# A change to a kernel

A Trainium2 kernel in Tile. Each change is traced through the code before it is run; then its result is given, and at the end why.

## The kernel

This version passes the check below.

~~~python
from contextlib import ExitStack
import concourse.bass as bass
import concourse.tile as tile
from concourse import mybir
from concourse._compat import with_exitstack
from concourse.masks import make_identity
F32 = mybir.dt.float32
F32R = mybir.dt.float32r
I32 = mybir.dt.int32
AF = mybir.ActivationFunctionType
ALU = mybir.AluOpType
AX = mybir.AxisListType
P = 128
EPS = 1e-5
@with_exitstack
def kernel_body(
    ctx: ExitStack,
    tc: tile.TileContext,
    x: bass.AP,
    Wq: bass.AP,
    Wk: bass.AP,
    Wv: bass.AP,
    Wg: bass.AP,
    Ws: bass.AP,
    Wo: bass.AP,
    g_norm: bass.AP,
    gate_w: bass.AP,
    up_w: bass.AP,
    down_w: bass.AP,
    gate_scale: bass.AP,
    up_scale: bass.AP,
    down_scale: bass.AP,
    out: bass.AP,
):
    nc = tc.nc
    B, T, D = x.shape
    DK = M = 64
    DV = 128
    H = Wq.shape[1] // DK
    FF = gate_w.shape[1]
    NT = T // P
    KC = D // P
    HG = 2
    NG = H // HG
    HM = HG * M
    HV = HG * DV
    TH = T // 2
    NH = NT * HG
    NFC = FF // P
    QSCALE = DK ** -0.5
    const = ctx.enter_context(tc.tile_pool(name="const", bufs=1))
    resid = ctx.enter_context(tc.tile_pool(name="resid", bufs=1))
    xpool = ctx.enter_context(tc.tile_pool(name="xpool", bufs=2))
    one = ctx.enter_context(tc.tile_pool(name="one", bufs=1))
    two = ctx.enter_context(tc.tile_pool(name="two", bufs=2))
    dram = ctx.enter_context(tc.tile_pool(name="dram", bufs=1, space=bass.MemoryType.DRAM))
    ps1 = ctx.enter_context(tc.tile_pool(name="ps1", bufs=1, space=bass.MemoryType.PSUM))
    ps2 = ctx.enter_context(tc.tile_pool(name="ps2", bufs=2, space=bass.MemoryType.PSUM))
    ps3 = ctx.enter_context(tc.tile_pool(name="ps3", bufs=3, space=bass.MemoryType.PSUM))
    turn = [0]
    def bank(name, n=None):
        if n is None:
            n = turn[0]
            turn[0] = (n + 1) % 3
        return ps1.tile([P, 512], F32, tag=f"bank{n}", name=name)
    ident = const.tile([P, P], F32, tag="ident", name="ident")
    make_identity(nc, ident)
    tri = const.tile([P, P], F32, tag="tri", name="tri")
    nc.gpsimd.memset(tri, 1.0)
    nc.gpsimd.affine_select(
        out=tri,
        in_=tri,
        compare_op=ALU.is_ge,
        fill=0.0,
        base=0,
        pattern=[[1, P]],
        channel_multiplier=-1,
    )
    mhalf = const.tile([P, NH], F32, tag="mhalf", name="mhalf")
    nc.gpsimd.memset(mhalf, -0.5)
    dsc = const.tile([P, D], F32, tag="dsc", name="dsc")
    NS = 2 * NFC + 1
    srow = const.tile([NS, P], F32, tag="srow", name="srow")
    scol = const.tile([P, NS], F32, tag="scol", name="scol")
    gwh = const.tile([P, 1], F32, tag="gwh", name="gwh")
    def load_scales():
        nc.gpsimd.dma_start(dsc, down_scale.partition_broadcast(P))
        nc.gpsimd.dma_start(srow[0:NFC, :], gate_scale.rearrange("(c p) -> c p", p=P))
        nc.gpsimd.dma_start(srow[NFC : 2 * NFC, :], up_scale.rearrange("(c p) -> c p", p=P))
        nc.gpsimd.dma_start(srow[2 * NFC : NS, :], g_norm.rearrange("(c p) -> c p", p=P))
    def scale_columns():
        pt = bank("ps_scol")
        nc.tensor.transpose(pt[:, :NS], srow, ident[:NS, :NS])
        nc.vector.tensor_copy(scol, pt[:, :NS])
        nc.vector.tensor_scalar_mul(gwh, scol[:, 2 * NFC : NS], 0.5)
    DELTA = 2.0 ** -12
    UNDER = 1.0 - 2.0 ** -13
    MATRICES = {"s": (Ws, HM), "k": (Wk, HM), "q": (Wq, HM), "v": (Wv, 2 * HV), "g": (Wg, HV)}
    wt = {}
    split = {}
    wo = {}
    work = []
    def other():
        if work:
            work.pop(0)[1]()
    def need(key):
        while any(name == key for name, _ in work):
            other()
    RAW = 1024
    raw, to_fetch = [], []
    for g in range(NG):
        names = [nm for nm in MATRICES if nm != "v" or g % 2 == 1 or g == 0]
        for nm in names:
            n = g if nm != "v" else 0 if g == 0 else (g + 1) // 2
            if nm != "v" or n < NG // 2:
                parts = max(1, KC * MATRICES[nm][1] // RAW)
                to_fetch += [(nm, n, part, KC // parts) for part in range(parts)]
    fetched = [0]
    def fetch():
        if to_fetch:
            nm, g, part, chunks = to_fetch.pop(0)
            src, width = MATRICES[nm]
            tag = f"raw{fetched[0] % 2}"
            fetched[0] += 1
            w = one.tile([P, RAW], F32, tag=tag, name=f"raw_{nm}_{g}_{part}")[:, : chunks * width]
            rows = src[part * chunks * P : (part + 1) * chunks * P, g * width : (g + 1) * width]
            nc.sync.dma_start(
                w.rearrange("p (c n) -> p c n", c=chunks), rows.rearrange("(c p) n -> p c n", p=P)
            )
            raw.append(w)
    def load_matrix(nm, g, first):
        width = MATRICES[nm][1]
        w = one.tile([P, 3, KC * width], F32R, tag=f"w_{nm}", name=f"w_{nm}_{g}")
        wt[nm] = w
        if not first:
            nc.sync.dma_start(w.bitcast(F32), split[nm, g])
            return
        scale = QSCALE if nm == "q" else 1.0
        pieces = KC * width // 512
        def source(n):
            per = min(pieces, RAW // 512)
            return raw[n // per - done[0]][:, n % per * 512 : (n % per + 1) * 512]
        done = [0]
        def high(n):
            nc.scalar.mul(w[:, 0, n * 512 : (n + 1) * 512], source(n), UNDER * scale)
        def rest(n):
            cols = slice(n * 512, (n + 1) * 512)
            hi, lo = w[:, 0, cols].bitcast(F32), w[:, 1, cols].bitcast(F32)
            if scale == 1.0:
                nc.vector.tensor_tensor(w[:, 1, cols], source(n), hi, ALU.subtract)
            else:
                nc.vector.scalar_tensor_tensor(
                    w[:, 1, cols], source(n), scale, hi, ALU.mult, ALU.subtract
                )
            nc.vector.scalar_tensor_tensor(w[:, 2, cols], hi, DELTA, lo, ALU.mult, ALU.subtract)
            if (n + 1) * 512 % RAW == 0 or n + 1 == pieces:
                raw.pop(0)
                done[0] += 1
                fetch()
            if n + 1 == pieces:
                split[nm, g] = dram.tile(
                    [P, 3, KC * width], F32, tag=f"split_{nm}_{g}", name=f"split_{nm}_{g}"
                )
                nc.sync.dma_start(split[nm, g], w.bitcast(F32))
        def step(n):
            if n + 1 < pieces:
                high(n + 1)
            rest(n)
        work.append((nm, lambda: high(0)))
        work.extend((nm, lambda n=n: step(n)) for n in range(pieces))
    def load_wo(g):
        wo[g] = one.tile([P, HG, D], F32, tag="w_o", name=f"w_o_{g}")
        nc.sync.dma_start(wo[g], Wo[g * HV : (g + 1) * HV, :].rearrange("(c p) n -> p c n", p=P))
    x1 = [resid.tile([P, NT, D], F32, tag=f"x1_{b}", name=f"x1_{b}") for b in range(B)]
    xs = {}
    def layernorm(b, which, n_bank=None):
        src = x1[b]
        dst = [
            xpool.tile([P, KC, T], F32R, tag=f"xs{i}", name=f"xs{which}_{b}_{i}")
            for i in range(4 - which)
        ]
        xs[b] = dst
        stats = two.tile([P, NT, 6], F32, tag="stats", name=f"stats{which}_{b}")
        mv = two.tile([P, NT, 2], F32, tag="mv", name=f"mv{which}_{b}")
        rstd = two.tile([P, NT], F32, tag="rstd", name=f"rstd{which}_{b}")
        xn, pts = {}, {}
        def measure(n):
            nc.vector.bn_stats(stats[:, n, :], src[:, n, :])
            nc.vector.bn_aggr(mv[:, n, :], stats[:, n, :])
            nc.vector.tensor_scalar_add(rstd[:, n : n + 1], mv[:, n, 1:2], EPS)
            nc.gpsimd.tensor_tensor(rstd[:, n : n + 1], rstd[:, n : n + 1], mhalf[:, n : n + 1], ALU.pow)
        def normalise(n):
            xn[n] = two.tile([P, D], F32, tag="xn", name=f"xn{which}_{b}_{n}")
            nc.vector.tensor_scalar(
                xn[n], src[:, n, :], mv[:, n, 0:1], rstd[:, n : n + 1], ALU.subtract, ALU.mult
            )
        def transposes(n):
            pt = bank(f"ps_xn{which}_{b}_{n}", n_bank).rearrange("p (c t) -> p c t", c=KC)
            for c in range(KC):
                nc.tensor.transpose(pt[:, c, :], xn[n][:, c * P : (c + 1) * P], ident)
            hi = dst[0][:, :, n * P : (n + 1) * P]
            if which == 1:
                nc.scalar.mul(hi, pt, UNDER)
            else:
                nc.scalar.copy(hi, pt)
            pts[n] = pt
        def parts(n):
            cols = slice(n * P, (n + 1) * P)
            hi, lo = dst[0][:, :, cols].bitcast(F32), dst[1][:, :, cols]
            nc.vector.tensor_tensor(lo, pts[n], hi, ALU.subtract)
            if which == 1:
                nc.vector.scalar_tensor_tensor(
                    dst[2][:, :, cols], lo.bitcast(F32), -1.0 / DELTA, hi, ALU.mult, ALU.add
                )
                nc.scalar.mul(lo, lo.bitcast(F32), 1.0 / DELTA)
        steps = [lambda n=n: measure(n) for n in range(NT)]
        steps.insert(2, lambda: normalise(0))
        steps.insert(4, lambda: normalise(1))
        for n in range(NT):
            steps.append(lambda n=n: transposes(n))
            if n + 2 < NT:
                steps.append(lambda n=n: normalise(n + 2))
            steps.append(lambda n=n: parts(n))
        return steps
    steps = []
    def next_steps(count=1):
        for _ in range(min(count, len(steps))):
            steps.pop(0)()
    QMAX = 464.0
    BIG = 3.0e38
    rounded = [
        dram.tile([P, 3, D], F32, tag=f"rounded_{c}", name=f"rounded_{c}") for c in range(NFC)
    ]
    to_round = [(c, m) for c in range(NFC) for m in range(3)]
    staged = []
    def stage():
        if to_round:
            c, m = to_round.pop(0)
            cols = slice(c * P, (c + 1) * P)
            w = one.tile([P, D], F32, tag="raw0", name=f"qw_{c}_{m}")
            if m < 2:
                src = (gate_w, up_w)[m][:, cols].rearrange("(c p) n -> p c n", p=P)
                nc.sync.dma_start(w.rearrange("p (c n) -> p c n", n=P), src)
            else:
                nc.sync.dma_start(w, down_w[cols, :])
            staged.append((c, m, w))
    def quantize():
        got = {}
        def first():
            c, m, w = got["w"] = staged.pop(0)
            at = one.tile([P, 2, D], F32, tag="raw1", name=f"q_{c}_{m}")
            a, t = got["a"], got["t"] = at[:, 0, :], at[:, 1, :]
            nc.vector.tensor_scalar(t.bitcast(I32), w.bitcast(I32), 0x7FFFFFFF, None, ALU.bitwise_and)
            nc.vector.tensor_scalar(a.bitcast(I32), w.bitcast(I32), 0x7F800000, None, ALU.bitwise_and)
        def second():
            a, t = got["a"], got["t"]
            nc.vector.tensor_scalar(t, t, QMAX, BIG, ALU.is_gt, ALU.mult)
            nc.vector.scalar_tensor_tensor(a, a, 2.0 ** -6, t, ALU.max, ALU.max)
        def third():
            (c, m, w), a, t = got["w"], got["a"], got["t"]
            nc.vector.scalar_tensor_tensor(t, a, 1.5 * 2.0 ** 20, w, ALU.mult, ALU.add)
            nc.vector.scalar_tensor_tensor(w, a, -1.5 * 2.0 ** 20, t, ALU.mult, ALU.add)
            nc.sync.dma_start(rounded[c][:, m, :], w)
            stage()
        return [first, second, third]
    def products(nm, c, col0, low):
        width = MATRICES[nm][1]
        return wt[nm][:, low, c * width + col0 : c * width + col0 + P]
    class Projection:
        def __init__(self, nm, b, col0, name):
            self.nm, self.b, self.col0, self.name = nm, b, col0, name
        def main(self, to):
            self.p = ps3.tile([P, T], F32, tag="proj", name=f"ps_{self.name}")
            for i in range(2):
                for c in range(KC):
                    nc.tensor.matmul(
                        self.p, products(self.nm, c, self.col0, i), xs[self.b][i][:, c, :],
                        start=(i == 0 and c == 0), stop=(i == 1 and c == KC - 1),
                    )
            self.to = to
            nc.scalar.mul(to, self.p, 1.0 + DELTA)
        def mixed(self):
            self.m = ps3.tile([P, T], F32, tag="proj", name=f"ps_{self.name}_m")
            for c in range(KC):
                nc.tensor.matmul(
                    self.m, products(self.nm, c, self.col0, 2), xs[self.b][2][:, c, :],
                    start=(c == 0), stop=(c == KC - 1),
                )
            nc.vector.tensor_tensor(self.to, self.to, self.m, ALU.subtract)
    def project(nm, b, name, to):
        p = Projection(nm, b, 0, name)
        p.main(to)
        p.mixed()
    def project_v(b, n, name, to):
        p = ps3.tile([P, 2 * HV], F32, tag="proj", name=f"ps_{name}")
        m = ps3.tile([P, 2 * HV], F32, tag="proj", name=f"ps_{name}_m")
        for dst, which in ((p, (0, 1)), (m, (2,))):
            for i in which:
                for c in range(KC):
                    nc.tensor.matmul(
                        dst,
                        xs[b][i][:, c, n * P : (n + 1) * P],
                        wt["v"][:, i, c * 2 * HV : (c + 1) * 2 * HV],
                        start=(i == which[0] and c == 0),
                        stop=(i == which[-1] and c == KC - 1),
                    )
            if dst is p:
                nc.scalar.mul(to, p, 1.0 + DELTA)
        nc.vector.tensor_tensor(to, to, m, ALU.subtract)
    def transpose_4(src, name):
        pt = bank(name).rearrange("p (n t) -> p n t", n=NT)
        for n in range(NT):
            s = src[:, n, :] if len(src.shape) == 3 else src[:, n * P : (n + 1) * P]
            nc.tensor.transpose(pt[:, n, :], s, ident)
        return pt
    def diagonal_blocks(lT, rT, name):
        pa = [bank(f"ps_{name}_{h}").rearrange("p (n t) -> p n t", n=NT) for h in range(HG)]
        for n in range(NT):
            cols = slice(n * P, (n + 1) * P)
            for h in range(HG):
                rows = slice(h * M, (h + 1) * M)
                nc.tensor.matmul(pa[h][:, n, :], lT[rows, cols], rT[rows, cols], start=True, stop=True)
        blocks = []
        for h in range(HG):
            a = one.tile([P, NT, P], F32, tag=f"a{h}", name=f"{name}_{h}")
            nc.vector.tensor_tensor(a, pa[h], tri.unsqueeze(1).to_broadcast([P, NT, P]), ALU.mult)
            blocks.append(a)
        return blocks
    def states(left, right, right0, width, name):
        pt = bank(name)[:, : (NT - 1) * width].rearrange("p (n w) -> p n w", w=width)
        for n in range(NT - 1):
            for h in range(HG):
                nc.tensor.matmul(
                    pt[h * M : (h + 1) * M, n, :],
                    left[:, n, h * M : (h + 1) * M],
                    right[:, n, right0 + h * width : right0 + (h + 1) * width],
                    start=True,
                    stop=True,
                )
        return pt
    def add_up(state, pt):
        nc.vector.tensor_copy(state[:, 0, :], pt[:, 0, :])
        for n in range(1, NT - 1):
            nc.vector.tensor_tensor(state[:, n, :], pt[:, n, :], state[:, n - 1, :], ALU.add)
    both_v = {}
    class Heads:
        def __init__(self, g, b):
            self.u, self.g, self.b = f"{g}_{b}", g, b
            self.v0 = g % 2 * HV
        def slots(self):
            self.eT = one.tile([P, T], F32, tag="eT", name=f"eT_{self.u}")
            project("s", self.b, f"s_{self.u}", self.eT)
            nc.vector.tensor_scalar(self.eT, self.eT, 32.0, -32.0, ALU.min, ALU.max)
            nc.scalar.activation(self.eT, self.eT, AF.Exp)
            self.rzT = one.tile([P, T], F32, tag="rzT", name=f"rzT_{self.u}")
        def keys(self):
            self.kT = one.tile([P, T], F32, tag="kT", name=f"kT_{self.u}")
            project("k", self.b, f"k_{self.u}", self.kT)
        def queries(self):
            self.qT = one.tile([P, T], F32, tag="qT", name=f"qT_{self.u}")
            project("q", self.b, f"q_{self.u}", self.qT)
        def values(self, n):
            if n == 0:
                both_v[self.b] = two.tile([P, NT, 2 * HV], F32, tag="v", name=f"v_{self.u}")
            project_v(self.b, n, f"v_{self.u}_{n}", both_v[self.b][:, n, :])
        def running_sum(self, half):
            cols = slice(half * TH, (half + 1) * TH)
            first = 0.0 if half == 0 else self.rzT[:, TH - 1 : TH]
            nc.vector.tensor_tensor_scan(
                self.rzT[:, cols], self.eT[:, cols], self.eT[:, cols], first, ALU.add, ALU.max
            )
        def inverse(self, n):
            cols = slice(n * P, (n + 1) * P)
            nc.vector.reciprocal(self.rzT[:, cols], self.rzT[:, cols])
        def turn_e(self):
            pt = transpose_4(self.eT, f"ps_e_{self.u}")
            self.e = one.tile([P, NT, HM], F32, tag="e", name=f"e_{self.u}")
            nc.scalar.copy(self.e, pt)
        def turn_k(self):
            pt = transpose_4(self.kT, f"ps_kn_{self.u}")
            self.kn = one.tile([P, NT, HM], F32, tag="kn", name=f"kn_{self.u}")
            nc.scalar.copy(self.kn, pt)
        def key_states(self):
            pt = states(self.kn, self.e, 0, M, f"ps_sk_{self.u}")
            self.sk = one.tile([P, NT - 1, M], F32, tag="sk", name=f"sk_{self.u}")
            add_up(self.sk, pt)
        def query_key(self):
            self.a = diagonal_blocks(self.kT, self.qT, f"a_{self.u}")
        def slot_scores(self):
            pok = ps2.tile([P, T], F32, tag="acc", name=f"ps_ok_{self.u}")
            for n in range(1, NT):
                cols = slice(n * P, (n + 1) * P)
                for h in range(HG):
                    rows = slice(h * M, (h + 1) * M)
                    nc.tensor.matmul(
                        pok[rows, cols], self.sk[rows, n - 1, :], self.qT[rows, cols],
                        start=(n == 1), stop=False,
                    )
            for n in range(NT):
                for h in range(HG):
                    rows = slice(h * M, (h + 1) * M)
                    nc.tensor.matmul(
                        pok[rows, n * P : (n + 1) * P],
                        self.e[:, n, rows],
                        self.a[h][:, n, :],
                        start=False,
                        stop=(n == NT - 1),
                    )
            self.okT = one.tile([P, T], F32, tag="kn", name=f"okT_{self.u}")
            nc.vector.tensor_tensor(self.okT, pok, self.rzT, ALU.mult)
        def softmax(self):
            pt = transpose_4(self.okT, f"ps_okn_{self.u}")
            pt = pt.rearrange("p n (h m) -> p (n h) m", m=M)
            mx = two.tile([P, NH], F32, tag="mx", name=f"mx_{self.u}")
            nc.vector.tensor_reduce(mx, pt, AX.X, ALU.max)
            nc.vector.tensor_scalar_mul(mx, mx, -1.0)
            self.ok = one.tile([P, NH, M], F32, tag="ok", name=f"ok_{self.u}")
            self.sm = two.tile([P, NH], F32, tag="sm", name=f"sm_{self.u}")
            for j in range(NH):
                nc.scalar.activation(
                    self.ok[:, j, :], pt[:, j, :], AF.Exp, bias=mx[:, j : j + 1],
                    accum_out=self.sm[:, j : j + 1],
                )
        def value_states(self):
            pt = states(self.e, both_v[self.b], self.v0, DV, f"ps_sv_{self.u}")
            self.sv = one.tile([P, NT - 1, DV], F32, tag="sv", name=f"sv_{self.u}")
            add_up(self.sv, pt)
        def slot_weights(self):
            ok = self.ok.rearrange("p (n h) m -> p n (h m)", h=HG)
            pt = transpose_4(ok, f"ps_w_{self.u}")
            self.wT = one.tile([P, T], F32, tag="kn", name=f"wT_{self.u}")
            nc.vector.tensor_tensor(self.wT, pt.rearrange("p n t -> p (n t)"), self.rzT, ALU.mult)
            nc.vector.scalar_tensor_tensor(self.sm, self.sm, EPS, self.sm, ALU.mult, ALU.mult)
        def weight_slot(self):
            self.bb = diagonal_blocks(self.eT, self.wT, f"b_{self.u}")
        def read_out(self):
            po = [
                ps2.tile([P, NT, DV], F32, tag="acc", name=f"ps_ov_{self.u}_{h}") for h in range(HG)
            ]
            for n in range(1, NT):
                for h in range(HG):
                    rows = slice(h * M, (h + 1) * M)
                    nc.tensor.matmul(
                        po[h][:, n, :],
                        self.wT[rows, n * P : (n + 1) * P],
                        self.sv[rows, n - 1, :],
                        start=(n == 1),
                        stop=False,
                    )
            for h in range(HG):
                for n in range(NT):
                    nc.tensor.matmul(
                        po[h][:, n, :],
                        self.bb[h][:, n, :],
                        both_v[self.b][:, n, self.v0 + h * DV : self.v0 + (h + 1) * DV],
                        start=False,
                        stop=(n == NT - 1),
                    )
            self.og = one.tile([P, HG, NT, DV], F32, tag="og", name=f"og_{self.u}")
            rs = two.tile([P, HG, NT], F32, tag="rs", name=f"rs_{self.u}")
            for h in range(HG):
                for n in range(NT):
                    nc.scalar.activation(
                        self.og[:, h, n, :], po[h][:, n, :], AF.Square, accum_out=rs[:, h, n : n + 1]
                    )
            nc.vector.scalar_tensor_tensor(
                rs, rs, 1.0 / DV, self.sm.rearrange("p (n h) -> p h n", h=HG), ALU.mult, ALU.add
            )
            nc.gpsimd.tensor_tensor(rs, rs, mhalf.rearrange("p (h n) -> p h n", h=HG), ALU.pow)
            for h in range(HG):
                for n in range(NT):
                    nc.scalar.activation(
                        self.og[:, h, n, :], po[h][:, n, :], AF.Copy, scale=rs[:, h, n : n + 1]
                    )
        def gate_main(self, h):
            if h == 0:
                self.sg = one.tile([P, HG, T], F32, tag="sg", name=f"sg_{self.u}")
            self.pg = Projection("g", self.b, h * DV, f"g_{self.u}_{h}")
            self.pg.main(self.sg[:, h, :])
        def gate_mixed(self, h):
            self.pg.mixed()
        def gate_silu(self, h):
            th = one.tile([P, T], F32, tag="th", name=f"th_{self.u}_{h}")
            nc.scalar.activation(th, self.sg[:, h, :], AF.Tanh, scale=0.5)
            nc.vector.scalar_tensor_tensor(
                self.sg[:, h, :], th, 1.0, self.sg[:, h, :], ALU.add, ALU.mult
            )
        def turn_output(self, h):
            if h == 0:
                self.oT = one.tile([P, HG, T], F32, tag="oT", name=f"oT_{self.u}")
            pt = transpose_4(self.og[:, h], f"ps_oT_{self.u}_{h}")
            nc.vector.scalar_tensor_tensor(
                self.oT[:, h, :], pt.rearrange("p n t -> p (n t)"), gwh, self.sg[:, h, :],
                ALU.mult, ALU.mult,
            )
        def project_output(self, n):
            pp = ps3.tile([P, D], F32, tag="proj", name=f"ps_o_{self.u}_{n}")
            for h in range(HG):
                nc.tensor.matmul(
                    pp,
                    self.oT[:, h, n * P : (n + 1) * P],
                    wo[self.g][:, h, :],
                    start=(h == 0),
                    stop=(h == HG - 1),
                )
            to = x1[self.b][:, n, :]
            nc.vector.tensor_tensor(to, to, pp, ALU.add)
    def attention(g, b, before, load):
        X = Heads(g, b)
        even = g % 2 == 0
        def output(n):
            if before:
                before.project_output(n)
        need("s")
        X.slots()
        load("s")
        if before:
            before.turn_output(0)
        other()
        need("k")
        X.keys()
        X.running_sum(0)
        load("k")
        if before:
            before.turn_output(1)
        need("q")
        X.queries()
        X.running_sum(1)
        X.inverse(0)
        load("q")
        X.turn_e()
        X.inverse(1)
        X.turn_k()
        next_steps()
        if even:
            need("v")
            X.values(0)
        else:
            output(0)
        X.inverse(2)
        X.key_states()
        if even:
            X.values(1)
        other()
        X.query_key()
        X.inverse(3)
        next_steps()
        if even:
            X.values(2)
            X.values(3)
            load("v")
        else:
            output(1)
        other()
        X.slot_scores()
        next_steps()
        X.value_states()
        other()
        need("g")
        X.gate_main(0)
        X.softmax()
        X.gate_mixed(0)
        other()
        output(0 if even else 2)
        next_steps()
        X.gate_main(1)
        X.slot_weights()
        X.gate_silu(0)
        X.gate_mixed(1)
        load("g")
        if even:
            output(1)
            other()
            output(2)
        next_steps()
        X.weight_slot()
        other()
        X.gate_silu(1)
        output(3)
        load("o")
        next_steps()
        other()
        X.read_out()
        next_steps(2)
        other()
        other()
        return X
    PLACES = (
        ["w_s", "w_k", "w_q", "w_v", "w_v", "w_v", "w_v", "w_g", "w_g", "xs2", "v", "xs2"]
    )
    SHARED = {"w_v": 4, "w_g": 2}
    fw = {}
    shared = {}
    def load_ffn(c):
        tag = PLACES[c]
        if tag in SHARED:
            if tag not in shared:
                w = one.tile([P, SHARED[tag], 3, D], F32R, tag=tag, name=f"wf_{c}")
                shared[tag] = [w[:, i] for i in range(SHARED[tag])]
            w = shared[tag].pop(0)
        else:
            pool = {"xs2": xpool, "v": two}.get(tag, one)
            w = pool.tile([P, 3, D], F32R, tag=tag, name=f"wf_{c}")
        nc.sync.dma_start(w.bitcast(F32), rounded[c])
        fw[c] = [w[:, i, :] for i in range(3)]
    def project_split(w, b, name):
        pp = ps3.tile([P, T], F32, tag="proj", name=name)
        for c in range(KC):
            for k in range(2):
                nc.tensor.matmul(
                    pp,
                    w[:, c * P : (c + 1) * P],
                    xs[b][k][:, c, :],
                    start=(c == 0 and k == 0),
                    stop=(c == KC - 1 and k == 1),
                )
        return pp
    KEPT = 3
    def ffn_hidden(b, c):
        u = f"{b}_{c}"
        gs = scol[:, c : c + 1]
        us = scol[:, NFC + c : NFC + c + 1]
        pg = project_split(fw[c][0], b, f"ps_fg_{u}")
        act = one.tile([P, T], F32, tag=("th", "kn")[c % 2], name=f"act_{u}")
        nc.scalar.activation(act, pg, AF.Silu, scale=gs)
        pu = project_split(fw[c][1], b, f"ps_fu_{u}")
        h = one.tile([P, T], F32, tag=("a0", "a1")[c % 2], name=f"h_{u}")
        nc.vector.scalar_tensor_tensor(h, pu, us, act, ALU.mult, ALU.mult)
        at = c - NFC + KEPT if b == B - 1 else -1
        tag = ("sg", "og", "oT")[at] if at >= 0 else ("raw0", "raw1")[c % 2]
        both = one.tile([P, 2, T], F32R, tag=tag, name=f"both_{u}")
        hi, lo = both[:, 0, :], both[:, 1, :]
        nc.scalar.copy(hi, h)
        nc.vector.tensor_tensor(lo, h, hi.bitcast(F32), ALU.subtract)
        return hi, lo
    def ffn_down(b, chunks, sums):
        def end(n):
            y = two.tile([P, D], F32, tag="xn", name=f"y_{b}_{n}")
            nc.vector.tensor_tensor(y, sums[n], dsc, ALU.mult)
            nc.vector.tensor_tensor(x1[b][:, n, :], x1[b][:, n, :], y, ALU.add)
            nc.sync.dma_start(out[b, n * P : (n + 1) * P, :], x1[b][:, n, :])
        last = chunks[-1][0] == NFC - 1
        for n in (2, 3, 0, 1):
            for c, parts in chunks:
                for k in range(2):
                    nc.tensor.matmul(
                        sums[n],
                        parts[k][:, n * P : (n + 1) * P],
                        fw[c][2],
                        start=(c == 0 and k == 0),
                        stop=(c == NFC - 1 and k == 1),
                    )
            if last and n > 1:
                end(n)
        if last:
            for n in range(2):
                end(n)
    EVERY = {
        mybir.EngineType.PE,
        mybir.EngineType.DVE,
        mybir.EngineType.Activation,
        mybir.EngineType.Pool,
        mybir.EngineType.SP,
    }
    with tc.manual_schedule(engines=EVERY):
        blocks = x[0].rearrange("(n p) d -> p n d", p=P)
        for n in range(NT):
            (nc.scalar if n % 2 else nc.sync).dma_start(x1[0][:, n, :], blocks[:, n, :])
        fetch()
        fetch()
        for nm in MATRICES:
            load_matrix(nm, 0, True)
        load_wo(0)
        first = layernorm(0, 1)
        for i, step in enumerate(first):
            step()
            if i == 6:
                other()
        for b in range(1, B):
            nc.sync.dma_start(x1[b], x[b].rearrange("(n p) d -> p n d", p=P))
        load_scales()
        units = [(g, b) for b0 in range(0, B, 2) for g in range(NG) for b in (b0, b0 + 1)]
        before = None
        to_come = [3 * NFC]
        for i, (g, b) in enumerate(units):
            last = i + 1 == len(units)
            def load(nm):
                after = (i + 1 + 2 * (nm == "v")) // 2 * 2
                if nm == "o":
                    if b % 2 == 0 and i > 0:
                        load_wo(g)
                elif b % 2 == 1 and after < len(units):
                    n = units[after][0]
                    load_matrix(nm, n // 2 if nm == "v" else n, after < len(units) // 2)
            if i == 0 or (g, b) == (0, 2):
                steps += layernorm(b + 1, 1)
            elif (g, b) == (NG - 1, 1):
                steps += layernorm(2, 1)
            elif last:
                steps += layernorm(0, 2)
            if (g, b) == (0, 2):
                assert not to_fetch and not raw
                stage()
            if b > 1:
                for _ in range(min(2 if g == 0 else 3 if g % 2 else 2, to_come[0])):
                    work += [("round", f) for f in quantize()]
                    to_come[0] -= 1
            before = attention(g, b, before, load)
            next_steps(len(steps))
            if i == 0:
                scale_columns()
        while work:
            other()
        assert not to_round and not staged
        for c in range(NFC):
            load_ffn(c)
        prev, kept = None, []
        for b in range(B):
            for c in range(NFC):
                h = ffn_hidden(b, c)
                if b == 0 and 0 < c < 3:
                    before.turn_output(c - 1)
                if b == 0 and 2 < c < 3 + NT:
                    before.project_output(c - 3)
                if c == 1 and b + 1 < B:
                    steps += layernorm(b + 1, 2, 2)
                if prev is not None:
                    pb, pc, parts = prev
                    if pc == 0:
                        sums = [
                            ps2.tile([P, D], F32, tag="acc", name=f"ps_fd_{pb}_{n}") for n in range(2)
                        ]
                        sums += [bank(f"ps_fe_{pb}_{n}", n) for n in range(2)]
                    if pb == B - 1 and pc >= NFC - KEPT:
                        kept.append((pc, parts))
                    else:
                        ffn_down(pb, [(pc, parts)], sums)
                if c > 1:
                    next_steps(2)
                prev = (b, c, h)
        ffn_down(B - 1, kept + [(c, h)], sums)
_INS = [
    "L0_attn_hidden_states",
    "L0_attn_Wq",
    "L0_attn_Wk",
    "L0_attn_Wv",
    "L0_attn_Wg",
    "L0_attn_Ws",
    "L0_attn_Wo",
    "L0_attn_g_norm_weight",
    "L0_ffn_gate_w",
    "L0_ffn_up_w",
    "L0_ffn_down_w",
    "L0_ffn_gate_scale",
    "L0_ffn_up_scale",
    "L0_ffn_down_scale",
]
_OUTS = [((4, 512, 512), "float32")]
def kernel(**inputs):
    import numpy as _np
    import concourse.bacc as _bacc
    import concourse.tile as _tile
    from concourse import mybir as _mybir
    from concourse.bass_utils import run_bass_kernel_spmd as _run
    nc = _bacc.Bacc("TRN2", target_bir_lowering=False, num_devices=1)
    arrays, args = {}, []
    for name in _INS:
        a = _np.ascontiguousarray(inputs[name])
        arrays[f"in_{name}_dram"] = a
        args.append(nc.dram_tensor(f"in_{name}_dram", a.shape, _mybir.dt.from_np(a.dtype), kind="ExternalInput").ap())
    for i, (shape, dtype) in enumerate(_OUTS):
        dt = _mybir.dt.from_np(_np.dtype(dtype))
        args.append(nc.dram_tensor(f"out_{i}_dram", shape, dt, kind="ExternalOutput").ap())
    with _tile.TileContext(nc) as tc:
        kernel_body(tc, *args)
    r = _run(nc, [arrays], core_ids=[0])
    got = tuple(r.results[0][f"out_{i}_dram"] for i in range(len(_OUTS)))
    return got[0]
~~~

## The check

Each version is built for the chip and then run in the instruction-level simulator with its race detector on. The run must end, and the outputs must be finite and agree with the reference within bounds. A version can fail by a data race, a semaphore race, a deadlock, NaN or inf, wrong values, a read of memory that it has not written, or a refusal by the build. The simulator fills memory that was never written with NaN and refuses most reads of bytes that still belong to an earlier tile. Tile gives a tile its slot at its first write; tiles of one tag take their slots in the order in which the code first writes them, while other ready work may be reordered; a deadlock over slots is found when the kernel is built. The race detector takes semaphore waits and drains, with what follows from them, as order. Queue order serves between TensorE's matmuls and transposes, except in the row-tile case below; on another engine it does not order a compute instruction's write after an earlier compute instruction's read, whatever the distance. It also counts as data races, when nothing orders them, two engines on one PSUM bank and 32-partition quadrant, reads included; two matmuls from different row tiles of one tiling mode into one bank and quadrant; and two Pool instructions in which different Q7 cores both read or both write the same 16 partitions, the cores being counted from each operand's start partition. A wait on an engine's compute instruction covers its earlier compute instructions. Most reads of SBUF or PSUM bytes last written under another tensor's name are refused, padding included.

## Change 1, to the kernel above

~~~diff
--- before.py
+++ after.py
@@ -58,10 +58,19 @@
     ps2 = ctx.enter_context(tc.tile_pool(name="ps2", bufs=2, space=bass.MemoryType.PSUM))
     ps3 = ctx.enter_context(tc.tile_pool(name="ps3", bufs=3, space=bass.MemoryType.PSUM))
     turn = [0]
+    held = {}
+    def once(step):
+        left = [step]
+        def run():
+            if left:
+                left.pop()()
+        return run
     def bank(name, n=None):
         if n is None:
             n = turn[0]
             turn[0] = (n + 1) % 3
+        if n in held:
+            held.pop(n)()
         return ps1.tile([P, 512], F32, tag=f"bank{n}", name=name)
     ident = const.tile([P, P], F32, tag="ident", name="ident")
     make_identity(nc, ident)
@@ -78,11 +87,15 @@
     )
     mhalf = const.tile([P, NH], F32, tag="mhalf", name="mhalf")
     nc.gpsimd.memset(mhalf, -0.5)
+    QMAX = 464.0
+    limits = const.tile([P, 2], F32, tag="limits", name="limits")
+    nc.gpsimd.memset(limits[:, 0:1], -QMAX)
+    nc.gpsimd.memset(limits[:, 1:2], 2.0 ** -6)
     dsc = const.tile([P, D], F32, tag="dsc", name="dsc")
     NS = 2 * NFC + 1
     srow = const.tile([NS, P], F32, tag="srow", name="srow")
     scol = const.tile([P, NS], F32, tag="scol", name="scol")
-    gwh = const.tile([P, 1], F32, tag="gwh", name="gwh")
+    gw = scol[:, 2 * NFC : NS]
     def load_scales():
         nc.gpsimd.dma_start(dsc, down_scale.partition_broadcast(P))
         nc.gpsimd.dma_start(srow[0:NFC, :], gate_scale.rearrange("(c p) -> c p", p=P))
@@ -92,7 +105,6 @@
         pt = bank("ps_scol")
         nc.tensor.transpose(pt[:, :NS], srow, ident[:NS, :NS])
         nc.vector.tensor_copy(scol, pt[:, :NS])
-        nc.vector.tensor_scalar_mul(gwh, scol[:, 2 * NFC : NS], 0.5)
     DELTA = 2.0 ** -12
     UNDER = 1.0 - 2.0 ** -13
     MATRICES = {"s": (Ws, HM), "k": (Wk, HM), "q": (Wq, HM), "v": (Wv, 2 * HV), "g": (Wg, HV)}
@@ -171,6 +183,10 @@
     def load_wo(g):
         wo[g] = one.tile([P, HG, D], F32, tag="w_o", name=f"w_o_{g}")
         nc.sync.dma_start(wo[g], Wo[g * HV : (g + 1) * HV, :].rearrange("(c p) n -> p c n", p=P))
+    steps = []
+    def next_step():
+        if steps:
+            steps.pop(0)()
     x1 = [resid.tile([P, NT, D], F32, tag=f"x1_{b}", name=f"x1_{b}") for b in range(B)]
     xs = {}
     def layernorm(b, which, n_bank=None):
@@ -213,20 +229,36 @@
                     dst[2][:, :, cols], lo.bitcast(F32), -1.0 / DELTA, hi, ALU.mult, ALU.add
                 )
                 nc.scalar.mul(lo, lo.bitcast(F32), 1.0 / DELTA)
-        steps = [lambda n=n: measure(n) for n in range(NT)]
-        steps.insert(2, lambda: normalise(0))
-        steps.insert(4, lambda: normalise(1))
-        for n in range(NT):
-            steps.append(lambda n=n: transposes(n))
+        if (b, which) == (0, 1):
+            for n in range(NT):
+                measure(n)
+                if n > 0:
+                    normalise(n - 1)
+                    transposes(n - 1)
+                if n > 1:
+                    parts(n - 2)
+                if n == 1:
+                    other()
+            normalise(NT - 1)
+            transposes(NT - 1)
+            parts(NT - 2)
+            parts(NT - 1)
+            return
+        key = f"xn{which}_{b}_"
+        todo = [(key + "m", lambda n=n: measure(n)) for n in range(NT)]
+        todo.insert(2, (key + "0", lambda: normalise(0)))
+        todo.insert(4, (key + "1", lambda: normalise(1)))
+        work[:0] = todo
+        def step(n):
+            need(key + "m")
+            need(key + str(n))
+            transposes(n)
+            run = once(lambda: parts(n))
+            held[(turn[0] - 1) % 3 if n_bank is None else n_bank] = run
+            work.insert(0, (f"xs_{b}", run))
             if n + 2 < NT:
-                steps.append(lambda n=n: normalise(n + 2))
-            steps.append(lambda n=n: parts(n))
-        return steps
-    steps = []
-    def next_steps(count=1):
-        for _ in range(min(count, len(steps))):
-            steps.pop(0)()
-    QMAX = 464.0
+                work.insert(1, (key + str(n + 2), lambda: normalise(n + 2)))
+        steps.extend(lambda n=n: step(n) for n in range(NT))
     BIG = 3.0e38
     rounded = [
         dram.tile([P, 3, D], F32, tag=f"rounded_{c}", name=f"rounded_{c}") for c in range(NFC)
@@ -237,7 +269,8 @@
         if to_round:
             c, m = to_round.pop(0)
             cols = slice(c * P, (c + 1) * P)
-            w = one.tile([P, D], F32, tag="raw0", name=f"qw_{c}_{m}")
+            tag = "qw" if (3 * c + m) % 2 else "raw0"
+            w = one.tile([P, D], F32, tag=tag, name=f"qw_{c}_{m}")
             if m < 2:
                 src = (gate_w, up_w)[m][:, cols].rearrange("(c p) n -> p c n", p=P)
                 nc.sync.dma_start(w.rearrange("p (c n) -> p c n", n=P), src)
@@ -250,12 +283,13 @@
             c, m, w = got["w"] = staged.pop(0)
             at = one.tile([P, 2, D], F32, tag="raw1", name=f"q_{c}_{m}")
             a, t = got["a"], got["t"] = at[:, 0, :], at[:, 1, :]
-            nc.vector.tensor_scalar(t.bitcast(I32), w.bitcast(I32), 0x7FFFFFFF, None, ALU.bitwise_and)
+            nc.scalar.activation(t, w, AF.Abs)
+            nc.scalar.activation(t, t, AF.Relu, bias=limits[:, 0:1])
+            nc.scalar.activation(t, t, AF.Identity, bias=limits[:, 1:2], scale=BIG)
+        def second():
+            (c, m, w), a, t = got["w"], got["a"], got["t"]
             nc.vector.tensor_scalar(a.bitcast(I32), w.bitcast(I32), 0x7F800000, None, ALU.bitwise_and)
-        def second():
-            a, t = got["a"], got["t"]
-            nc.vector.tensor_scalar(t, t, QMAX, BIG, ALU.is_gt, ALU.mult)
-            nc.vector.scalar_tensor_tensor(a, a, 2.0 ** -6, t, ALU.max, ALU.max)
+            nc.vector.tensor_tensor(a, a, t, ALU.max)
         def third():
             (c, m, w), a, t = got["w"], got["a"], got["t"]
             nc.vector.scalar_tensor_tensor(t, a, 1.5 * 2.0 ** 20, w, ALU.mult, ALU.add)
@@ -287,9 +321,11 @@
                     start=(c == 0), stop=(c == KC - 1),
                 )
             nc.vector.tensor_tensor(self.to, self.to, self.m, ALU.subtract)
-    def project(nm, b, name, to):
+    def project(nm, b, name, to, between=None):
         p = Projection(nm, b, 0, name)
         p.main(to)
+        if between:
+            between()
         p.mixed()
     def project_v(b, n, name, to):
         p = ps3.tile([P, 2 * HV], F32, tag="proj", name=f"ps_{name}")
@@ -353,25 +389,24 @@
             nc.vector.tensor_scalar(self.eT, self.eT, 32.0, -32.0, ALU.min, ALU.max)
             nc.scalar.activation(self.eT, self.eT, AF.Exp)
             self.rzT = one.tile([P, T], F32, tag="rzT", name=f"rzT_{self.u}")
-        def keys(self):
+        def keys(self, between):
             self.kT = one.tile([P, T], F32, tag="kT", name=f"kT_{self.u}")
-            project("k", self.b, f"k_{self.u}", self.kT)
-        def queries(self):
+            project("k", self.b, f"k_{self.u}", self.kT, between)
+        def queries(self, between):
             self.qT = one.tile([P, T], F32, tag="qT", name=f"qT_{self.u}")
-            project("q", self.b, f"q_{self.u}", self.qT)
+            project("q", self.b, f"q_{self.u}", self.qT, between)
         def values(self, n):
             if n == 0:
                 both_v[self.b] = two.tile([P, NT, 2 * HV], F32, tag="v", name=f"v_{self.u}")
             project_v(self.b, n, f"v_{self.u}_{n}", both_v[self.b][:, n, :])
-        def running_sum(self, half):
-            cols = slice(half * TH, (half + 1) * TH)
-            first = 0.0 if half == 0 else self.rzT[:, TH - 1 : TH]
-            nc.vector.tensor_tensor_scan(
-                self.rzT[:, cols], self.eT[:, cols], self.eT[:, cols], first, ALU.add, ALU.max
-            )
-        def inverse(self, n):
-            cols = slice(n * P, (n + 1) * P)
-            nc.vector.reciprocal(self.rzT[:, cols], self.rzT[:, cols])
+        def running_sum(self):
+            self.z = one.tile([P, T], F32, tag="kn", name=f"z_{self.u}")
+            nc.vector.tensor_tensor_scan(self.z, self.eT, self.eT, 0.0, ALU.add, ALU.max)
+            nc.scalar.activation(self.rzT, self.z, AF.Ln)
+            nc.scalar.activation(self.rzT, self.rzT, AF.Exp, scale=-1.0)
+        def inverse(self):
+            nc.vector.scalar_tensor_tensor(self.z, self.z, -1.0, self.rzT, ALU.mult, ALU.mult)
+            nc.vector.scalar_tensor_tensor(self.rzT, self.z, 2.0, self.rzT, ALU.add, ALU.mult)
         def turn_e(self):
             pt = transpose_4(self.eT, f"ps_e_{self.u}")
             self.e = one.tile([P, NT, HM], F32, tag="e", name=f"e_{self.u}")
@@ -413,14 +448,15 @@
             pt = pt.rearrange("p n (h m) -> p (n h) m", m=M)
             mx = two.tile([P, NH], F32, tag="mx", name=f"mx_{self.u}")
             nc.vector.tensor_reduce(mx, pt, AX.X, ALU.max)
-            nc.vector.tensor_scalar_mul(mx, mx, -1.0)
             self.ok = one.tile([P, NH, M], F32, tag="ok", name=f"ok_{self.u}")
+            nc.vector.tensor_tensor(
+                self.ok, pt, mx.unsqueeze(2).to_broadcast([P, NH, M]), ALU.subtract
+            )
+            nc.scalar.activation(self.ok, self.ok, AF.Exp)
             self.sm = two.tile([P, NH], F32, tag="sm", name=f"sm_{self.u}")
-            for j in range(NH):
-                nc.scalar.activation(
-                    self.ok[:, j, :], pt[:, j, :], AF.Exp, bias=mx[:, j : j + 1],
-                    accum_out=self.sm[:, j : j + 1],
-                )
+        def softmax_sum(self):
+            nc.vector.tensor_reduce(self.sm, self.ok, AX.X, ALU.add)
+            nc.vector.scalar_tensor_tensor(self.sm, self.sm, EPS, self.sm, ALU.mult, ALU.mult)
         def value_states(self):
             pt = states(self.e, both_v[self.b], self.v0, DV, f"ps_sv_{self.u}")
             self.sv = one.tile([P, NT - 1, DV], F32, tag="sv", name=f"sv_{self.u}")
@@ -430,7 +466,6 @@
             pt = transpose_4(ok, f"ps_w_{self.u}")
             self.wT = one.tile([P, T], F32, tag="kn", name=f"wT_{self.u}")
             nc.vector.tensor_tensor(self.wT, pt.rearrange("p n t -> p (n t)"), self.rzT, ALU.mult)
-            nc.vector.scalar_tensor_tensor(self.sm, self.sm, EPS, self.sm, ALU.mult, ALU.mult)
         def weight_slot(self):
             self.bb = diagonal_blocks(self.eT, self.wT, f"b_{self.u}")
         def read_out(self):
@@ -459,19 +494,21 @@
             self.og = one.tile([P, HG, NT, DV], F32, tag="og", name=f"og_{self.u}")
             rs = two.tile([P, HG, NT], F32, tag="rs", name=f"rs_{self.u}")
             for h in range(HG):
-                for n in range(NT):
-                    nc.scalar.activation(
-                        self.og[:, h, n, :], po[h][:, n, :], AF.Square, accum_out=rs[:, h, n : n + 1]
-                    )
+                nc.scalar.activation(self.og[:, h], po[h], AF.Square)
+                nc.vector.tensor_reduce(rs[:, h, :], self.og[:, h], AX.X, ALU.add)
             nc.vector.scalar_tensor_tensor(
                 rs, rs, 1.0 / DV, self.sm.rearrange("p (n h) -> p h n", h=HG), ALU.mult, ALU.add
             )
             nc.gpsimd.tensor_tensor(rs, rs, mhalf.rearrange("p (h n) -> p h n", h=HG), ALU.pow)
-            for h in range(HG):
-                for n in range(NT):
-                    nc.scalar.activation(
-                        self.og[:, h, n, :], po[h][:, n, :], AF.Copy, scale=rs[:, h, n : n + 1]
-                    )
+            self.po, self.rs = po, rs
+        def scale_output(self):
+            nc.vector.tensor_tensor(
+                self.og[:, 0], self.po[0], self.rs[:, 0].unsqueeze(2).to_broadcast([P, NT, DV]), ALU.mult
+            )
+            for n in range(NT):
+                nc.scalar.activation(
+                    self.og[:, 1, n, :], self.po[1][:, n, :], AF.Copy, scale=self.rs[:, 1, n : n + 1]
+                )
         def gate_main(self, h):
             if h == 0:
                 self.sg = one.tile([P, HG, T], F32, tag="sg", name=f"sg_{self.u}")
@@ -481,16 +518,18 @@
             self.pg.mixed()
         def gate_silu(self, h):
             th = one.tile([P, T], F32, tag="th", name=f"th_{self.u}_{h}")
-            nc.scalar.activation(th, self.sg[:, h, :], AF.Tanh, scale=0.5)
-            nc.vector.scalar_tensor_tensor(
-                self.sg[:, h, :], th, 1.0, self.sg[:, h, :], ALU.add, ALU.mult
-            )
+            nc.scalar.activation(th, self.sg[:, h, :], AF.Exp, scale=-1.0)
+            nc.scalar.activation(th, th, AF.Ln, bias=1.0)
+            nc.scalar.activation(th, th, AF.Exp, scale=-1.0)
+            return th
+        def gate_mult(self, h, th):
+            nc.vector.tensor_tensor(self.sg[:, h, :], self.sg[:, h, :], th, ALU.mult)
         def turn_output(self, h):
             if h == 0:
                 self.oT = one.tile([P, HG, T], F32, tag="oT", name=f"oT_{self.u}")
             pt = transpose_4(self.og[:, h], f"ps_oT_{self.u}_{h}")
             nc.vector.scalar_tensor_tensor(
-                self.oT[:, h, :], pt.rearrange("p n t -> p (n t)"), gwh, self.sg[:, h, :],
+                self.oT[:, h, :], pt.rearrange("p n t -> p (n t)"), gw, self.sg[:, h, :],
                 ALU.mult, ALU.mult,
             )
         def project_output(self, n):
@@ -511,49 +550,53 @@
         def output(n):
             if before:
                 before.project_output(n)
+        need(f"xs_{b}")
         need("s")
         X.slots()
         load("s")
         if before:
-            before.turn_output(0)
+            before.scale_output()
         other()
         need("k")
-        X.keys()
-        X.running_sum(0)
+        X.keys(X.running_sum)
         load("k")
-        if before:
-            before.turn_output(1)
+        other()
         need("q")
-        X.queries()
-        X.running_sum(1)
-        X.inverse(0)
+        X.queries(X.inverse)
         load("q")
         X.turn_e()
-        X.inverse(1)
-        X.turn_k()
-        next_steps()
         if even:
+            X.turn_k()
             need("v")
             X.values(0)
-        else:
-            output(0)
-        X.inverse(2)
-        X.key_states()
-        if even:
+            if before:
+                before.turn_output(0)
+            X.key_states()
             X.values(1)
-        other()
-        X.query_key()
-        X.inverse(3)
-        next_steps()
-        if even:
+            other()
+            if before:
+                before.turn_output(1)
+            X.query_key()
             X.values(2)
+            other()
+            next_step()
             X.values(3)
             load("v")
         else:
+            if before:
+                before.turn_output(0)
+            X.turn_k()
+            if before:
+                before.turn_output(1)
+            X.key_states()
+            X.query_key()
+            output(0)
+            other()
+            next_step()
             output(1)
         other()
         X.slot_scores()
-        next_steps()
+        next_step()
         X.value_states()
         other()
         need("g")
@@ -561,27 +604,28 @@
         X.softmax()
         X.gate_mixed(0)
         other()
+        th = X.gate_silu(0)
         output(0 if even else 2)
-        next_steps()
+        next_step()
         X.gate_main(1)
+        X.gate_mult(0, th)
         X.slot_weights()
-        X.gate_silu(0)
+        X.softmax_sum()
         X.gate_mixed(1)
         load("g")
+        th = X.gate_silu(1)
         if even:
             output(1)
             other()
             output(2)
-        next_steps()
+        next_step()
         X.weight_slot()
-        other()
-        X.gate_silu(1)
+        X.gate_mult(1, th)
         output(3)
         load("o")
-        next_steps()
         other()
+        next_step()
         X.read_out()
-        next_steps(2)
         other()
         other()
         return X
@@ -671,11 +715,7 @@
         for nm in MATRICES:
             load_matrix(nm, 0, True)
         load_wo(0)
-        first = layernorm(0, 1)
-        for i, step in enumerate(first):
-            step()
-            if i == 6:
-                other()
+        layernorm(0, 1)
         for b in range(1, B):
             nc.sync.dma_start(x1[b], x[b].rearrange("(n p) d -> p n d", p=P))
         load_scales()
@@ -693,20 +733,21 @@
                     n = units[after][0]
                     load_matrix(nm, n // 2 if nm == "v" else n, after < len(units) // 2)
             if i == 0 or (g, b) == (0, 2):
-                steps += layernorm(b + 1, 1)
+                layernorm(b + 1, 1)
             elif (g, b) == (NG - 1, 1):
-                steps += layernorm(2, 1)
+                layernorm(2, 1)
             elif last:
-                steps += layernorm(0, 2)
+                layernorm(0, 2)
             if (g, b) == (0, 2):
                 assert not to_fetch and not raw
                 stage()
             if b > 1:
-                for _ in range(min(2 if g == 0 else 3 if g % 2 else 2, to_come[0])):
+                for _ in range(min(0 if units[i] == (0, 2) else 3 if g % 2 else 2, to_come[0])):
                     work += [("round", f) for f in quantize()]
                     to_come[0] -= 1
             before = attention(g, b, before, load)
-            next_steps(len(steps))
+            while steps:
+                next_step()
             if i == 0:
                 scale_columns()
         while work:
@@ -714,16 +755,20 @@
         assert not to_round and not staged
         for c in range(NFC):
             load_ffn(c)
+        assert not work and not steps
         prev, kept = None, []
         for b in range(B):
+            need(f"xs_{b}")
             for c in range(NFC):
                 h = ffn_hidden(b, c)
+                if b == 0 and c == 0:
+                    before.scale_output()
                 if b == 0 and 0 < c < 3:
                     before.turn_output(c - 1)
                 if b == 0 and 2 < c < 3 + NT:
                     before.project_output(c - 3)
                 if c == 1 and b + 1 < B:
-                    steps += layernorm(b + 1, 2, 2)
+                    layernorm(b + 1, 2, 2)
                 if prev is not None:
                     pb, pc, parts = prev
                     if pc == 0:
@@ -736,7 +781,10 @@
                     else:
                         ffn_down(pb, [(pc, parts)], sums)
                 if c > 1:
-                    next_steps(2)
+                    for _ in range(2):
+                        other()
+                    if c > 5:
+                        next_step()
                 prev = (b, c, h)
         ffn_down(B - 1, kept + [(c, h)], sums)
 _INS = [
~~~

### Trace

1. Diff in order.
- `held`, `once`, and `bank` popping a held callback: tags bank0 to bank2.
- New `limits` const tile; `gwh` replaced by `gw = scol[:, 2 * NFC : NS]`.
- `steps`/`next_step` moved; `layernorm` pushes measure and normalise into `work`, transposes into `steps`, `parts` into `work` and `held`; xs, xn, banks.
- `stage` alternates tags raw0 and a new `qw`; the quantizer's mask runs on ScalarE.
- `project` takes `between`; the scan writes `z` in tag `kn`; the reciprocal becomes Ln, Exp and a Newton step.
- Softmax and the output norm use whole-tile operations; `scale_output` moves into the next unit, so the `acc` banks are held longer.
- The gate uses Exp, Ln, Exp through `th`.
- The attention order, quantizer counts and FFN pacing change.

2. Space. Does `qw` (2048 B) still fit? `PLACES` has 12 entries, so NFC = 12 and NS = 25. Per partition, with 32-byte padding:
- const: 512+512+32+2048+512+128+32 = 3776.
- resid: 4×8192 = 32768.
- xpool: 2×3×8192 = 49152.
- one: raw 8192, w_s/k/q/v/g 55296, w_o 4096, a0/a1 4096, eT/rzT/kT/qT 8192, e 2048, kn 2048, sk 768, ok 2048, sv 1536, og 4096, sg 4096, th 2048, oT 4096, qw 2048 = 104704.
- two: 2×(96+32+32+2048+8192+3×32) = 20992.

The sum is 211392. The Trainium skill's SBUF page gives about 208 KiB usable. That leaves about 1,400 B: tight, but it fits.

3. `bank` and `held`. Can a bank be reused before its `parts` is traced? `bank` sets `turn` to n+1, so after `transposes(n)` the index `(turn[0] - 1) % 3` is the bank used; with `n_bank` it is 2. A later `bank` on that index runs `held.pop(n)()` before making the tile. The queued copy of the same `once` then does nothing, and a stale held entry is equally empty. `parts` never calls `bank`, so there is no recursion. Closed.

4. Rotation at the FFN. `sums` pins banks 0 and 1 from c = 1, while `turn_output(1)` takes a rotating bank at c = 2. Is it bank 2? Each unit uses turn_e, turn_k, key_states, query_key 2, softmax, value_states, slot_weights, weight_slot 2 = 10, plus 2 for the output of the unit before. The quantizer's 36 parts call for at least 8 groups; with 8 there are 16 units: 160 + 15×2 + 5 layernorms×4 + 1 = 211, which is 1 mod 3. `turn_output(0)` takes bank 1 and is read before `sums` reuses it; `turn_output(1)` takes bank 2. Each further group adds 4 units of 12, again 0 mod 3. The count is the one before the change, since `while steps: next_step()` drains everything.

5. The first layernorm, direct. T0 uses bank0, T1 bank1, T2 bank2. Before T3 returns to bank0, `parts(0)` has run at n = 2. xn has two slots: normalise(2) follows T0, normalise(3) follows T1. It returns before any use of `work` except one `other()`, which pops `high(0)` of "s".

6. The queued layernorm. After `work[:0] = todo`, the measures come first. Step 0 calls `need` for "m" and "0", transposes, then queues `parts(0)` and normalise(2). If step 1 runs at once, the queue becomes parts1, norm3, parts0, norm2. Does norm3 before norm2 block the slots? xn0 and xn1 both have their transposes traced already, so both slots can be released. Step 2 needs "2" and forces it. `need(f"xs_{b}")` then forces all `parts` before the first projection. For b = 1, the x1[1] DMA is traced before the unit loop and waits for nothing that the queued measures produce.

7. FFN pacing. At c = 1 six items are queued; c = 2, 3, 4 pop them in pairs. Steps 0 to 3 run at c = 6, 7, 8, 9, with `parts(3)` at c = 10. Bank 2 is reused through `held`. `need` at the next b covers any remainder. Tag xn is next used by `y`, after these reads.

8. `kn`. Per unit the first writes are z, kn, okT, wT. z waits for the previous wT, read by weight_slot and read_out, both traced earlier. z's last read is `inverse`, inside `queries`, and turn_k follows in both branches. The Newton step gives z ← −z·r, r ← (z+2)·r, which is correct. z lies between e^-32 and 512·e^32, inside fp32.

9. `acc` and `og`. po occupies both acc slots until `before.scale_output()`, after X.slots. The next acc tile is pok in slot_scores, later. For the last unit, scale_output is at FFN c = 0 and `sums` at c = 1. VectorE reads po[0], ScalarE po[1]: different banks. Squares of po[0] by ScalarE precede VectorE's read through `rs`, via the reduce and Pool pow. og is overwritten after the reduce reads it; Tile tracks both. The next og follows turn_output(1).

10. Softmax. `ok` is pt minus the maximum, with one PSUM input, then Exp in place. `softmax_sum` writes sm and squares it with EPS before read_out reads it. Values equal those of the old accumulator.

11. Gate. `th` for h = 0 is read by gate_mult(0) before gate_silu(1) writes the single slot. x·exp(−ln(1+e^−x)) equals the old tanh form once the 0.5 in gwh is dropped, and gw drops it. scol is written after unit 0, and the first turn_output is in unit 1. Overflow would need g near −88, far from normalised projections. `bias=1.0` is a plain constant; the Trainium skill describes bias as an immediate or a pointer.

12. Quantizer. For |w| ≤ 464, relu gives 0, and 0·3e38 + 2^-6 is the old floor. Above 464 even one fp32 step (2^-15) gives about 1e34, which times 1.5·2^20 overflows as before, so NaN cases match. `limits` columns are filled by memset on the same core partitions. Counts with 8 groups: (0,2) none, (0,3) 2, odd groups 24, other even groups 12 = 38, at least 36, so `to_round` empties. Each third stages the next w before the next first pops it. raw0 begins after `assert not to_fetch and not raw`, and every first-half matrix has been forced by `need`.

13. Weighing. No slot cycle, uncovered bank or value change was found. The riskiest new access is the delayed read of `pts[n]` by `parts`, closed by `held.pop(n)()` ahead of the bank's next tile. The remaining doubts are the margin of about 1,400 B and the handling of a literal activation bias. The forecast is a pass.

Verdict before the run: it passes the check (chance of passing: 80 in 100).

### Result

The version passed the check.

## Why change 1 passed

A near version deadlocked:

~~~text
DeadlockException: Deadlock detected!
Tile ps_b_7_1_0_5334 (needed by I-5336, InstMatmult from kernel.py::346) is waiting for a slot of tag 'bank0' of pool 'ps1' (bufs=1); all of that tag's slots are held by ps_xn1_2_2_5290.
Tile w_o_0_5751 (needed by I-5752, InstDMACopy from kernel.py::176) is waiting for a slot of tag 'w_o' of pool 'one' (bufs=1); all of that tag's slots are held by w_o_7_5025.
If the tiles on a line above must be live at the same time, raise bufs= for their tag or give some of them another tag.
  line 810, in kernel: with _tile.TileContext(nc) as tc:
~~~

From that version to this one:

~~~diff
--- before.py
+++ after.py
@@ -59,8 +59,17 @@
     ps3 = ctx.enter_context(tc.tile_pool(name="ps3", bufs=3, space=bass.MemoryType.PSUM))
     turn = [0]
+    held = {}
+    def once(step):
+        left = [step]
+        def run():
+            if left:
+                left.pop()()
+        return run
     def bank(name, n=None):
         if n is None:
             n = turn[0]
             turn[0] = (n + 1) % 3
+        if n in held:
+            held.pop(n)()
         return ps1.tile([P, 512], F32, tag=f"bank{n}", name=name)
     ident = const.tile([P, P], F32, tag="ident", name="ident")
@@ -242,7 +251,10 @@
         work[:0] = todo
         def step(n):
+            need(key + "m")
             need(key + str(n))
             transposes(n)
-            work.insert(0, (f"xs_{b}", lambda: parts(n)))
+            run = once(lambda: parts(n))
+            held[(turn[0] - 1) % 3 if n_bank is None else n_bank] = run
+            work.insert(0, (f"xs_{b}", run))
             if n + 2 < NT:
                 work.insert(1, (key + str(n + 2), lambda: normalise(n + 2)))
~~~

The weakest place is the delayed read of a layernorm bank. `transposes(n)` fills one of three single-slot banks, while `parts(n)`, its last reader, sits in `work`.

In unit (7,1) the branch `(g, b) == (NG - 1, 1)` queues `layernorm(2, 1)`. Its third step takes bank0 as ps_xn1_2_2. `slot_weights` then takes bank1, the fourth step bank2, and `weight_slot` asks for bank0 again. For an odd group no `other()` stands between the third step and `weight_slot`, and the fourth step's `need` finds normalise(3) already popped. So in the near version `parts(2)` came after the matmul that needs its bank. The message says this: ps_b_7_1_0 waits for bank0, held by ps_xn1_2_2.

Here `held.pop(n)()` runs that `parts` before the new tile is made, and `once` empties the queued copy. The w_o_0 line is likely a consequence: `load_wo(0)` waits for w_o_7, whose last readers come after the stalled matmul.

`need(key + "m")` also differs. It keeps normalise(3), inserted near the front, from overtaking measure(3). The message does not show that fault; not run.

On a chip. No chip run of this version is shown, and a pass in the simulator leaves that open.

The trace in hindsight. The forecast was right. Step 3 decided it: `held.pop(n)()` runs before the bank's next tile, and `parts` takes no bank itself.

Step 4 is false in "With 8 there are 16 units": `units` covers both pairs of batches, 2×8×2 = 32. The sum is 320 + 31×2 + 20 + 1 = 403, not 211. Both are 1 mod 3, so the banks it names stand.

The message confirms the eight groups that step 4 inferred, since ps_b_7_1_0 and ps_xn1_2_2 share unit (NG−1, 1). The pass settles the margin of about 1,400 B and the literal bias for the build and simulator only. The 12 chunks of step 2, read from `PLACES`, and the gate range in step 11 rest on inference, as FF and the input values are not printed.

To carry over. When, under `tc.manual_schedule`, the last read of a single-slot PSUM bank is moved into a work queue, count the bank calls up to the bank's next tile and check that a line forces that read to be traced first.
